# A change to a kernel

A Trainium2 kernel in raw Bass. Each change is traced through the code before it is run; then its result is given, and at the end why.

## The inputs

The reference program's inputs, by name, type and shape:

~~~text
x: float32 [8, 1024, 64]
adj: float32 [1024, 1024]
L0_gnn_H: float32 [1024, 64]
L0_gnn_W: float32 [64, 64]
L0_gnn_W_ind: float32 [64, 64]
L0_gnn_a_node: float32 [64]
L0_gnn_a_gn: float32 [64]
L0_gnn_a_ge: float32 [64]
L0_gnn_fcW: float32 [64, 128]
L0_gnn_fcb: float32 [128]
L0_gnn_av: float32 [128]
L1_gnn_Wh: float32 [8, 64, 128]
L1_gnn_bh: float32 [8, 128]
L1_gnn_W_out: float32 [1024, 64]
L1_gnn_b_out: float32 [64]
~~~

## The kernel

This version passes the check below. Parts that the changes do not touch are left out, as marked.

~~~python
# ... lines 1 to 3 stand in the diff
FP32, FP16, BF16, I32 = mybir.dt.float32, mybir.dt.float16, mybir.dt.bfloat16, mybir.dt.int32
ALU, ACT, AX = mybir.AluOpType, mybir.ActivationFunctionType, mybir.AxisListType
RMAX = bass.bass_isa.ReduceOp.max
P = 128
B = 8
N = 1024
F = 64
T = N // P
BP = B // 2
BF = B * F
E = 64
HEADS = 8
HID = 128
HALF = 512
WCOL = 2 * P + 2
MASKED = -1e30
XS = 64.0
PSC = 16384.0
GTOP = 4.0
# ... lines 23 to 28 stand in the diff
        sems = {}
        def s(name):
            if name not in sems:
                sems[name] = ctx.enter_context(nc.semaphore(name))
            return sems[name]
        def sb(name, shape, dt=FP32, c=ctx):
            return c.enter_context(nc.sbuf_tensor(name, shape, dt))
        ident = sb("ident", [P, P])
        ident16 = sb("ident16", [P, P], FP16)
        x1 = sb("x1", [P, B, T, F])
        adj_mask = sb("adj_mask", [P, T, N], BF16)
        g_hi = sb("g_hi", [P, HEADS, P], FP16)
        g_lo = sb("g_lo", [P, HEADS, P], FP16)
        fold16 = sb("fold16", [P, P], FP16)
        fold = sb("fold", [P, P])
        h_unit = sb("h_unit", [P, 1])
        h_inv = sb("h_inv", [P, 1])
        h_scale = sb("h_scale", [P, 1])
        z_scale = sb("z_scale", [P, 1])
        g_scale = sb("g_scale", [P, HEADS])
        w_out = sb("w_out", [P, HEADS, P])
        bh = sb("bh", [P, HEADS])
# ... lines 51 to 56 left out
        adjT = sb("adjT", [P, T, N], c=L0)
        x_t = sb("x_t", [P, BP, N], c=L0)
# ... lines 59 to 61 left out
        tmp_a = sb("tmp_a", [P, 2, N], c=L0)
        tmp_b = sb("tmp_b", [P, 2, N], c=L0)
# ... lines 64 to 70 left out
        node_block = sb("node_block", [P, P], c=L0)
# ... lines 72 to 81 left out
        h_top = sb("h_top", [P, F], c=L0)
# ... lines 83 to 87 left out
        mask_n = sb("mask_n", [P, T, E], c=L0)
# ... lines 89 to 113 left out
        ax = sb("ax", [P, B, N], FP16)
        x2 = sb("x2", [P, B, T, P], FP16)
        y_hi = sb("y_hi", [P, 2, N], FP16)
        y_lo = sb("y_lo", [P, 2, N], FP16)
        masked = sb("masked", [P, 2, N])
        probs = sb("probs", [P, 2, N])
# ... lines 120 to 125 stand in the diff
        osum = sb("osum", [P, 2, HALF])
        onorm = sb("onorm", [P, HALF])
        w2 = sb("w2", [P, P])
        zc = sb("zc", [P, 2, HALF])
        zm = sb("zm", [P, 2, HALF])
        cat = sb("cat", [P, HEADS, N])
        squares = [w[:].rearrange("p a n -> p (a n)").rearrange("p (b t f) -> p b t f", b=B // 2, f=F) for w in (masked, probs)]
        ps = ctx.enter_context(nc.psum_tensor("ps", [P, 8, HALF], FP32))
        def pair_in(q):
            return (tmp_a if q in (2, 3) else tmp_d)[:, q % 2, :]
# ... lines 136 to 153 left out
        def link(ins):
            chained[0] += 1
            ins.then_inc(s("dve_chain"), 1)
            nc.vector.wait_ge(s("dve_chain"), chained[0])
        def centre(tag, xs, mean):
            v = nc.vector
            link(v.tensor_reduce(mean, xs, axis=AX.X, op=ALU.add))
            link(v.tensor_scalar(mean, mean, 1.0 / F, None, ALU.mult))
            v.tensor_tensor(xs, xs, mean.unsqueeze(3).to_broadcast([P, xs.shape[1], xs.shape[2], F]), ALU.subtract).then_inc(s(tag + "centred"), 1)
        def variance(dve, tag, half, sq, var):
            v = nc.vector
            dve.wait_ge(s(tag + "square"), half + 1)
            link(v.tensor_reduce(var, sq, axis=AX.X, op=ALU.add))
            v.tensor_scalar(var, var, 1.0 / F, EPS, ALU.mult, ALU.add).then_inc(s(tag + "var"), 1)
        def deviation(dve, tag):
            dve.wait_ge(s(tag + "sqrt"), 1)
            link(nc.vector.reciprocal(ln_var[:], ln_var[:]))
        block = ctx.enter_context(nc.Block())
        @block.sync
        def _(sp):
            sp.dma_start(ident[:], a["consts"][:, 0:P]).then_inc(s("consts_in"), 16)
            sp.dma_start(tri[:], a["consts"][:, P:P + E]).then_inc(s("consts_in"), 16)
            sp.dma_start(slot_no[:], a["consts"][:, P + E:P + 2 * E]).then_inc(s("consts_in"), 16)
            for b in range(B):
# ... lines 178 to 184 stand in the diff
                    sp.wait_ge(s("deg_sum"), t - 1)
                sp.dma_start(tmp_d[:, t % 2, :], a["adj"][t * P:t * P + P, :]).then_inc(s(f"adj_in{t % 2}"), 16)
# ... lines 187 to 196 stand in the diff
            sp.wait_ge(s("out_stored"), 64)
        @block.scalar
        def _(act):
            act.dma_start(w_t[:], a["WT"]).then_inc(s("w_in"), 16)
# ... lines 201 to 203 left out
            for half in range(2):
                r = slice(half * F, half * F + F)
# ... lines 206 to 213 left out
            act.dma_start(bh[:], a["bhT"]).then_inc(s("wo_in"), 16)
# ... lines 215 to 218 left out
            for q in range(1, 2 * BP, 2):
                act.wait_ge(s("xt_made"), q + 1)
                act.activation(x_t[:, q // 2, HALF:N], ps[:, q % 4, :], ACT.Copy).then_inc(s("xt_out1"), 1)
            def degree(t):
# ... lines 223 to 225 left out
                act.activation(tmp_b[:, 1, :], tmp_d[:, t % 2, :], ACT.Copy, accum_out=deg[:, t:t + 1]).then_inc(s("deg_sum"), 1)
            for i in range(1, T * BP, 2):
# ... lines 228 to 230 left out
                act.activation(proj[:, i // BP, i % BP, :], ps[:, i % 4, 0:WCOL], ACT.Copy).then_inc(s("proj_out1"), 1)
            act.wait_ge(s("wh_in"), 32)
            for h in range(HEADS):
                if h:
                    act.wait_ge(s("w_square"), h)
                act.activation(tmp_b[:, 0, 0:F], w_all[:, h, 0:F], ACT.Square, accum_out=w_norm[:, h:h + 1]).then_inc(s("w_square"), 1)
# ... lines 237 to 240 left out
            for bp in range(BP):
# ... lines 242 to 244 left out
                act.activation(tmp_b[:, 0, :], tmp_a[:, 0, :], ACT.Exp, scale=-1.0, bias=edge_max[:, bp:bp + 1],
# ... lines 246 to 249 left out
                act.activation(tmp_c[:, 0, :], ps[:, 6:8, :], ACT.Copy).then_inc(s("edge_tr_out"), 1)
            act.wait_ge(s("aggt_out"), 1)
            act.activation(he_r[:], agg_t[:], ACT.Relu).then_inc(s("he_re"), 1)
            act.activation(he_e[:], agg_t[:], ACT.Exp).then_inc(s("he_re"), 1)
# ... lines 254 to 256 left out
            act.activation(tmp_b[:, 1, 0:BF], ps[:, 5, :], ACT.Tanh, bias=fc_b[:]).then_inc(s("he_tanh"), 1)
            def pair(js):
                for j in js:
# ... lines 260 to 262 left out
                    act.activation(tmp_c[:, j % 2, 0:HALF], ps[:, 4 + j % 2, :], ACT.Tanh, bias=fc_b[:]).then_inc(s("pair_tanh"), 1)
            pair(range(8))
            def slots(tag, start, end):
                act.sem_inc(s(tag + "exp"), 2)
                act.sem_inc(s(tag + "th"), 1)
                act.sem_inc(s(tag + "coef"), 1)
                def weights(m, u):
                    act.wait_ge(s(tag + "bl"), m + 1)
                    act.wait_ge(s(tag + "wgt"), m + 1)
                    act.activation(th[:], bl[:], ACT.Tanh, scale=0.5).then_inc(s(tag + "th"), 1)
                    act.wait_ge(s(tag + "sx"), m + 1)
                    act.wait_ge(s(tag + "vc"), 4 * m + 1)
                    act.activation(coef[:, u], sx[:], ACT.Exp).then_inc(s(tag + "coef"), 1)
# ... lines 276 to 282 stand in the diff
                    relu_exp(0, 0)
                def slot(m, u, last=False):
                    relu_exp(m, 1)
                    relu_exp(m, 2)
# ... lines 287 to 292 left out
                with act.Fori(0, (end - start) // 2 - 1) as pair:
                    for u in range(2):
                        slot(pair * 2 + u, u)
                for u in range(2):
                    slot(end - start - 2 + u, u, last=(u == 1))
# ... lines 298 to 308 left out
            pair(range(8, 32))
            act.wait_ge(s("pair_score"), 32)
            act.activation(tmp_b[0:16, 0, 0:HALF], ps[0:16, 7, :], ACT.Tanh, scale=0.5).then_inc(s("pair_th"), 1)
            layer_norm_act(act, "ln0_", [half_batches(g_sum, half) for half in range(2)], [half_batches(industry, half) for half in range(2)])
# ... lines 313 to 330 stand in the diff
                act.activation(osum[:, cc, :], ps[:, 6, :], ACT.Copy).then_inc(s("osum"), 1)
            def take_proj(v, cc, out_unit):
                act.wait_ge(s("projected"), 2 * v + cc + 2)
                act.wait_ge(s("cat"), 2 * v + cc + 1)
                act.nop(nofuse=True)
# ... lines 336 to 342 stand in the diff
                    act.wait_ge(s("scores"), 8 * (v - 1) + 1)
                act.nop(nofuse=True)
                act.activation(at(y_hi, v % 2, slice(cc * HALF, cc * HALF + HALF)), ps[:, 7, :], ACT.Copy).then_inc(s("y_hi"), 1)
            def take_h(q, cc):
                act.wait_ge(s("h_made"), 2 * q + cc + 3)
                act.nop(nofuse=True)
                act.activation(at(ax, q, slice(cc * HALF, cc * HALF + HALF)), ps[:, 7, :], ACT.Copy, scale=h_inv[:]).then_inc(s("h_hi"), 1)
            def take_back(b):
                act.wait_ge(s("h_t"), b + 1)
                act.activation(x2[:, b], ps[:, 7, :].bitcast(FP16), ACT.Copy).then_inc(s("h_x2"), 1)
            def unit(v, first=False, last=False, out_unit=False, h_batch=None, late=False, prev_out=None, next_out=None, back=()):
                prev_out = out_unit if prev_out is None else prev_out
                for t in range(T):
                    for t_back, b in back:
                        if t == t_back + 1:
                            take_back(b)
                    if t == 0 and late:
                        take_proj(v - 2, 1, out_unit)
                    if t == (1 if late else 0) and not first:
                        take_y(v, 1)
                    if t == 0 and not first:
                        take_sum(v - 1, 0)
                    if t == 3 and not first:
                        take_proj(v - 1, 0, prev_out)
                    if t == 4:
                        if not last:
                            take_y(v + 1, 0)
                        if not first:
                            take_sum(v - 1, 1)
                    if t in (5, 6) and h_batch is not None:
                        take_h(h_batch, t - 5)
                    if t == 7 and not first and h_batch is None:
                        take_proj(v - 1, 1, prev_out)
                    if t < 7:
                        exp(v, t + 1)
                    elif not last:
                        exp(v + 1, 0)
                    hi(v, t)
# ... lines 381 to 386 left out
            act.sem_inc(s("probs"), 2)
            act.sem_inc(s("osum"), 1)
            def take_x_t(b):
                act.wait_ge(s("xt16"), b + 1)
                act.activation(ax[:, b, :], ps[:, 4 + b % 2, :].bitcast(FP16), ACT.Copy).then_inc(s("ax"), 1)
# ... lines 392 to 401 left out
            with act.Fori(1, HEADS + 1) as v:
                unit(v)
            with act.Fori(1, B - 1) as q:
                unit(q * HEADS + 1, h_batch=q - 1)
                unit(q * HEADS + 2, late=True)
                with act.Fori(3, HEADS + 1) as j:
# ... lines 408 to 410 left out
            with act.Fori((B - 1) * HEADS + 3, B * HEADS - 1) as v:
                unit(v)
            v0 = B * HEADS
            unit(v0 - 1, next_out=True, back=((0, 0), (4, 1)))
            unit(v0, out_unit=True, prev_out=False, back=((0, 2), (4, 3)))
            unit(v0 + 1, out_unit=True, h_batch=B - 1, back=((0, 4),))
            unit(v0 + 2, out_unit=True, late=True, back=((4, 5),))
            unit(v0 + 3, out_unit=True, back=((0, 6), (4, 7)))
            with act.Fori(v0 + 4, v0 + B - 1) as v:
                unit(v, out_unit=True)
# ... lines 421 to 427 stand in the diff
                act.wait_ge(s("ln1_var"), half + 1)
                var = ln_var[:, 4 * T * half:4 * T * half + 4 * T]
                act.activation(var, var, ACT.Sqrt).then_inc(s("ln1_sqrt"), 1)
        @block.tensor
        def _(pe):
# ... lines 433 to 438 left out
            for q in range(2 * BP):
                if q >= 4:
                    pe.wait_ge(s(f"xt_out{q % 2}"), (q - 4) // 2 + 1)
                for i in range(4):
                    t = (q % 2) * 4 + i
                    last = nc.tensor.transpose(ps[:, q % 4, i * P:i * P + P],
                                               x_nat[:, t, q // 2 * 2:q // 2 * 2 + 2, :].rearrange("p b f -> p (b f)"), ident[:])
# ... lines 446 to 514 left out
            nc.tensor.matmul(ps[:, 6, :], av_all[:], tmp_b[:, 1, 0:BF], start=True, stop=True).then_inc(s("se_made"), 1)
# ... lines 516 to 544 left out
            def slots(tag, start, end):
                pe.sem_inc(s(tag + "diff"), 1)
# ... lines 547 to 563 left out
                def slot(m, u, last=False):
# ... lines 565 to 599 left out
            for i in range(4):
                last = nc.tensor.transpose(ps[:, 6, i * 16:i * 16 + 16], tmp_b[0:16, 1, i * P:i * P + P], ident[0:16, 0:16])
            last.then_inc(s("pair_wgt_t"), 1)
            def at(w, i, *rest):
                return w[(slice(None), i) + rest] if isinstance(i, int) else w[(slice(None), bass.ds(i, 1)) + rest].squeeze(1)
            def batch_of(v, out_unit):
                return v - B * HEADS if out_unit else v // HEADS
            def scores(v, t, out_unit):
                pe.wait_ge(s("masked"), 8 * v + t + 1)
                if t % 4 == 0:
                    pe.wait_ge(s("y_out"), 2 * v + t // 4 + 1)
                for part, y in enumerate((y_hi, y_lo)):
                    for c in range(2):
                        last = nc.tensor.matmul(ps[:, c, :], at(y, v % 2, slice(t * P, t * P + P)),
                                                at(ax, batch_of(v, out_unit), slice(c * HALF, c * HALF + HALF)),
                                                start=(part == 0), stop=(part == 1), skip_group_check=True)
# ... lines 616 to 633 stand in the diff
            def repeat_inverse(v, cc):
                pe.wait_ge(s("rinv"), 2 * v + cc + 3)
                for i in range(4):
                    last = nc.tensor.transpose(ps[:, 7, i * P:i * P + P], rinv[:, 4 * cc + i:4 * cc + i + 1].to_broadcast([P, P]), ident[:])
# ... lines 638 to 643 left out
            def make_y(v, cc, out_unit):
                x_t_parts = at(ax, batch_of(v, out_unit), slice(cc * HALF, cc * HALF + HALF))
                if out_unit:
                    nc.tensor.matmul(ps[:, 7, :], fold16[:], x_t_parts, start=True, stop=True).then_inc(s("y"), 1)
                else:
                    nc.tensor.matmul(ps[:, 7, :], at(g_hi, v % HEADS, slice(0, P)), x_t_parts, start=True, stop=False)
                    nc.tensor.matmul(ps[:, 7, :], at(g_lo, v % HEADS, slice(0, P)), x_t_parts, start=False, stop=True).then_inc(s("y"), 1)
            def make_h(q, cc):
                pe.wait_ge(s("cat"), 2 * HEADS * q + 2 * HEADS + cc + 1)
                for h in range(HEADS):
                    last = nc.tensor.matmul(ps[:, 7, :], w_out[:, h, :], cat[:, h, cc * HALF:cc * HALF + HALF], start=(h == 0), stop=(h == HEADS - 1))
                last.then_inc(s("h_made"), 1)
            def unit(v, first=False, last=False, out_unit=False, h_batch=None, late=False, prev_out=None, next_out=None, back=()):
                o = out_unit
                prev_out = o if prev_out is None else prev_out
                next_out = o if next_out is None else next_out
                for t in range(T):
                    if t < 7:
                        scores(v, t + 1, o)
                    elif not last:
                        scores(v + 1, 0, next_out)
                    if t >= 5:
# ... lines 666 to 672 stand in the diff
                    for t_back, b in back:
                        if t == t_back:
                            pe.wait_ge(s("y_out"), 2 * v + 2 + t // 4)
                            for m in range(T):
                                last_t = nc.tensor.transpose(ps[:, 7, :].bitcast(FP16)[:, m * P:m * P + P], ax[:, b, m * P:m * P + P], ident16[:])
# ... lines 678 to 692 left out
                    if t == 4 and h_batch is not None:
                        pe.wait_ge(s("y_out"), 2 * v + 3)
                        make_h(h_batch, 0)
                    if t == 5 and h_batch is not None:
                        pe.wait_ge(s("h_lo"), 2 * h_batch + 1)
                        make_h(h_batch, 1)
                    if t == (5 if h_batch is None else 6) and not first:
                        if h_batch is not None:
                            pe.wait_ge(s("h_lo"), 2 * h_batch + 2)
                        elif last:
# ... lines 703 to 716 left out
            pe.sem_inc(s("pT"), 2)
            pe.sem_inc(s("scores"), 1)
            pe.sem_inc(s("projected"), 1)
            pe.sem_inc(s("h_made"), 2)
            pe.sem_inc(s("pv"), 8)
            pe.sem_inc(s("rinv_rows"), 2)
# ... lines 723 to 753 left out
            v0 = B * HEADS
# ... lines 755 to 762 left out
            def output(b):
                pe.wait_ge(s("cat"), 2 * (v0 + b) + 4)
# ... lines 765 to 773 left out
            pe.wait_ge(s("masked"), 8 * v + 9)
# ... lines 775 to 790 left out
        def _(dve):
            v = nc.vector
            v.memset(w_block[:], 0.0).then_inc(s("w_block_zero"), 1)
            link(v.memset(node_block[:], 0.0))
            v.memset(ones[:], 1.0).then_inc(s("ones_made"), 1)
            dve.wait_ge(s("consts_in"), 48)
            v.tensor_copy(ident16[:], ident[:])
            for dup in range(2):
                v.tensor_tensor(fold[:, dup * F:dup * F + F], ident[:, 0:F], ident[:, F:P], ALU.add)
                v.tensor_tensor(fold16[:, dup * F:dup * F + F], ident[:, 0:F], ident[:, F:P], ALU.add)
            dve.wait_ge(s("wa_made"), 1)
            dve.wait_ge(s("w_block_zero"), 1)
# ... lines 803 to 811 stand in the diff
                v.tensor_copy(x_t[:, q // 2, 0:HALF], ps[:, q % 4, :]).then_inc(s("xt_out0"), 1)
            def mask_adj(t):
                dve.wait_ge(s(f"adj_in{t % 2}"), 16 * (t // 2 + 1))
                v.tensor_scalar(adj_mask[:, t, :], tmp_d[:, t % 2, :], 0.0, MASKED, ALU.is_equal, ALU.mult).then_inc(s("mask_made"), 1)
            for i in range(0, T * BP, 2):
                if i in (0, 4):
# ... lines 818 to 824 stand in the diff
            mask_adj(2)
            dve.wait_ge(s("cnt_made"), 1)
            v.scalar_tensor_tensor(tmp_a[0:E, 1, :], ps[0:E, 6:8, :].rearrange("p a b -> p (a b)"), 0.0, mask_t[0:E, :], ALU.is_equal, ALU.add).then_inc(s("eff_made"), 1)
            mask_adj(3)
            dve.wait_ge(s("rank_made"), 1)
            dve.wait_ge(s("eff_made"), 1)
            v.tensor_tensor(rank[:], ps[0:E, 6:8, :].rearrange("p a b -> p (a b)"), tmp_a[0:E, 1, :], ALU.mult).then_inc(s("rank_out"), 1)
            link(v.memset(max_all[:], 0.0))
# ... lines 833 to 839 stand in the diff
            link(v.tensor_tensor(mask_n[:], mask_n[:], node_empty[:].unsqueeze(2).to_broadcast([P, T, E]), ALU.add))
            link(v.tensor_scalar(mask_n[:], mask_n[:], -MASKED, MASKED, ALU.mult, ALU.add))
            mask_adj(5)
            mask_adj(6)
            def industry_mean(t):
                dve.wait_ge(s("ind_made"), t + 1)
                v.tensor_scalar(industry[:, t, :], ps[:, 2 + t % 2, :], deg[:, t:t + 1], None, ALU.mult).then_inc(s("ind_out"), 1)
            def scale_g():
                dve.wait_ge(s("g_made"), 1)
                gp = ps[:, 1, :].rearrange("p (h f) -> p h f", h=HEADS)
                v.tensor_reduce(g_abs[:], gp, axis=AX.X, op=ALU.max, apply_absolute_value=True).then_inc(s("g_abs"), 1)
                dve.wait_ge(s("g_max"), 1)
                v.tensor_scalar(g_max[:], g_max[:], 1.0 / GTOP, 1e-30, ALU.mult, ALU.max).then_inc(s("g_max"), 1)
                dve.wait_ge(s("g_max"), 2)
                link(v.reciprocal(g_inv[:], g_max[:]))
                v.tensor_scalar(g_scale[:], g_max[:], -1.0 / (XS * XS), None, ALU.mult)
                for dup in range(2):
                    link(v.tensor_tensor(g_hi[:, :, dup * F:dup * F + F], gp, g_inv[:].unsqueeze(2).to_broadcast([P, HEADS, F]), ALU.mult))
                gs = tmp_d[:, 0, 0:BF].rearrange("p (h f) -> p h f", h=HEADS)
                link(v.tensor_tensor(gs, gp, g_inv[:].unsqueeze(2).to_broadcast([P, HEADS, F]), ALU.mult))
                for dup in range(2):
                    v.tensor_tensor(g_lo[:, :, dup * F:dup * F + F], gs, g_hi[:, :, 0:F], ALU.subtract).then_inc(s("g_out"), 1)
                dve.wait_ge(s("w_norm"), 1)
                dve.wait_ge(s("wo_in"), 80)
                link(v.tensor_scalar(b_abs[:], bh[:], -1.0, None, ALU.mult))
                link(v.tensor_tensor(b_abs[:], b_abs[:], bh[:], ALU.max))
                link(v.scalar_tensor_tensor(w_norm[:], w_norm[:], float(F) ** 0.5, b_abs[:], ALU.mult, ALU.add))
                wa = tmp_c[:, 1, 0:HALF].rearrange("p (h f) -> p h f", h=HEADS)
                link(v.tensor_scalar(wa, w_out[:, :, 0:F], -1.0, None, ALU.mult))
                link(v.tensor_tensor(wa, wa, w_out[:, :, 0:F], ALU.max))
# ... lines 870 to 882 stand in the diff
                    dve.wait_ge(s("edge_exp"), bp)
                e_s = ps[:, 4:6, :].rearrange("p a b -> p (a b)")
                link(v.tensor_copy(tmp_a[:, 1, :], e_s))
                v.scalar_tensor_tensor(tmp_a[:, 1, :], e_s, 0.2, tmp_a[:, 1, :], ALU.mult, ALU.max).then_inc(s("edge_lk"), 1)
                dve.wait_ge(s("edge_lk"), bp + 1)
                v.tensor_tensor_reduce(out=tmp_a[:, 0, :], in0=tmp_a[:, 1, :], in1=edge_bias[:], scale=-1.0, scalar=3e38,
                                       op0=ALU.add, op1=ALU.min, accum_out=edge_max[:, bp:bp + 1]).then_inc(s("edge_masked"), 1)
                if bp == 0:
                    mask_adj(7)
                    dve.wait_ge(s("deg_sum"), T)
                    link(v.tensor_scalar(deg[:], deg[:], 1.0, None, ALU.max))
                    link(v.reciprocal(deg[:], deg[:]))
# ... lines 895 to 900 left out
                link(v.reciprocal(edge_inv[:, bp:bp + 1], edge_sum[:, bp:bp + 1]))
                industry_mean(2 * bp + 1)
                dve.wait_ge(s("agg_made"), bp + 1)
                for half in range(2):
                    r = slice(half * F, half * F + F)
                    v.tensor_scalar(agg[:, 2 * bp + half, :], ps[r, 0, bp * P + half * F:bp * P + half * F + F], edge_inv[r, bp:bp + 1], None, ALU.mult).then_inc(s("agg_out"), 1)
# ... lines 907 to 909 left out
            link(v.scalar_tensor_tensor(he_r[:], he_e[:], 1.0, he_r[:], ALU.min, ALU.add))
            v.tensor_scalar(he_r[:], he_r[:], -1.0, None, ALU.add).then_inc(s("he_made"), 1)
            dve.wait_ge(s("fc_in"), 80)
            link(v.memset(av_row[:], 0.0))
            v.tensor_scalar(av_row[:, 0, 15:16], av[:], -1.0, None, ALU.mult).then_inc(s("av_row"), 1)
            v.tensor_copy(av_row[:, 1, 15:16], av[:]).then_inc(s("av_row"), 1)
            v.tensor_copy(av_all[:], av[:].to_broadcast([P, P])).then_inc(s("av_all_made"), 1)
# ... lines 917 to 921 left out
            v.tensor_scalar(av_all[:], ident[:], -1.0, None, ALU.mult).then_inc(s("neg_ident"), 1)
# ... lines 923 to 934 left out
            def slots(tag, start, end):
                dve.sem_inc(s(tag + "extra_read"), 1)
                dve.sem_inc(s(tag + "wgt"), 1)
                dve.sem_inc(s(tag + "zw"), 2)
                dve.sem_inc(s(tag + "v"), 2)
# ... lines 940 to 945 left out
                def scores(m):
# ... lines 947 to 950 left out
                    v.tensor_tensor(bl[:].rearrange("p t (a b) -> p t a b", a=BP), ex[:, :, 0:8].rearrange("p t (a b) -> p t a b", a=BP), hn, ALU.add).then_inc(s(tag + "bl"), 1)
                    dve.wait_ge(s(tag + "coef"), m + 1)
                    v.tensor_tensor(sx[:], ex[:, :, 8:16], se_max[:], ALU.subtract).then_inc(s(tag + "extra_read"), 1)
                    v.tensor_scalar(vb[:], ex[:, :, 16:17].rearrange("p t a -> p (t a)"), -MASKED, MASKED, ALU.mult, ALU.add).then_inc(s(tag + "extra_read"), 1)
                    dve.wait_ge(s(tag + "extra_read"), 2 * m + 3)
                    v.tensor_tensor(sx[:], sx[:], vb[:].unsqueeze(2).to_broadcast([P, T, B]), ALU.add).then_inc(s(tag + "sx"), 1)
                def weight(m, u):
# ... lines 958 to 960 left out
                    v.tensor_scalar(wgt[:, u], th[:], -0.5, 0.5, ALU.mult, ALU.add).then_inc(s(tag + "wgt"), 1)
                def blend(m, u, c):
# ... lines 963 to 974 left out
                    v.tensor_tensor(zz, zz, proj[:, 2 * c:2 * c + 2, :, 0:P], ALU.add).then_inc(s(tag + "z"), 1)
                def elu(m, c):
# ... lines 977 to 979 left out
                    v.scalar_tensor_tensor(tmp_d[:, c % 2, :], tmp_c[:, c % 2, :], 1.0, tmp_b[:, c % 2, :], ALU.min, ALU.add).then_inc(s(tag + "v"), 1)
# ... lines 981 to 985 left out
                def slot(m, u, last=False):
# ... lines 987 to 1023 left out
            def g_mean(bp):
                gb = g_sum[:, :, bp * P:bp * P + P].rearrange("p t (b f) -> p t b f", b=2)
                link(v.tensor_tensor(gb, gb, coef_sum[:, :, 2 * bp:2 * bp + 2].unsqueeze(3).to_broadcast([P, T, 2, F]), ALU.mult))
                v.tensor_scalar(gb, gb, -1.0, None, ALU.add).then_inc(s("g_final"), 1)
# ... lines 1028 to 1033 left out
            v.tensor_scalar(tmp_b[0:16, 1, 0:HALF], tmp_b[0:16, 0, 0:HALF], 0.5, 0.5, ALU.mult, ALU.add).then_inc(s("pair_wgt"), 1)
# ... lines 1035 to 1040 left out
            link(v.tensor_tensor(d, d, wgt[:, 0, :, 0:4].unsqueeze(3).to_broadcast([P, T, 4, F]), ALU.mult))
            link(v.tensor_tensor(half_batches(industry, 0), x_nat[:, :, 0:4, :], d, ALU.add))
# ... lines 1043 to 1048 left out
            for half in range(2):
                v.tensor_tensor(x1[:, 4 * half:4 * half + 4, :, :].transpose([0, 2, 1, 3]), half_batches(industry, half),
                                by_batches(ln_var, half).unsqueeze(3).to_broadcast([P, T, 4, F]), ALU.mult).then_inc(s("x1_ready"), 1)
            def at(w, i, *rest):
                return w[(slice(None), i) + rest] if isinstance(i, int) else w[(slice(None), bass.ds(i, 1)) + rest].squeeze(1)
            def mask(v, t):
                dve.wait_ge(s("scores"), 8 * v + t + 2)
                dve.wait_ge(s("probs"), 8 * v + t + 1)
# ... lines 1057 to 1067 stand in the diff
                nc.vector.reciprocal(rinv[:, 4 * cc:4 * cc + 4], sums[:, 4 * cc:4 * cc + 4]).then_inc(s("rinv"), 1)
            def normalise(v, cc):
                dve.wait_ge(s("rinv_rows"), 2 * v + cc + 3)
                dve.wait_ge(s("osum"), 2 * v + cc + 2)
                dve.wait_ge(s("projected"), 2 * v + cc + 1)
                nc.vector.tensor_tensor(onorm[:], osum[:, cc, :], ps[:, 7, :], ALU.mult).then_inc(s("normed"), 1)
            def take_y(v, cc):
                half = slice(cc * HALF, cc * HALF + HALF)
                dve.wait_ge(s("y_hi"), 2 * v + cc + 1)
                nc.vector.tensor_tensor(at(y_lo, v % 2, half), ps[:, 7, :], at(y_hi, v % 2, half), ALU.subtract).then_inc(s("y_out"), 1)
            def take_h(q, cc):
                dve.wait_ge(s("h_hi"), 2 * q + cc + 1)
                half = slice(cc * HALF, cc * HALF + HALF)
                low = ax[F:P, q, half] if isinstance(q, int) else ax[F:P, bass.ds(q, 1), half].squeeze(1)
                nc.vector.scalar_tensor_tensor(low, ps[F:P, 7, :], h_inv[F:P, :], low, ALU.mult, ALU.subtract).then_inc(s("h_lo"), 1)
            def unit(v, first=False, last=False, out_unit=False, h_batch=None, late=False, prev_out=None, next_out=None, back=()):
                for t in range(T):
                    if t in (5, 6) and h_batch is not None:
                        take_h(h_batch, t - 5)
                    if t < 7:
                        mask(v, t + 1)
                    elif not last:
                        if not out_unit:
                            dve.wait_ge(s("masked"), 8 * v + 9)
                            following = h_scale[:] if next_out else g_scale[:, bass.ds((v + 1) % HEADS, 1)]
                            nc.vector.tensor_copy(cur_scale[:], following).then_inc(s("cur_scale"), 1)
                            dve.wait_ge(s("cur_scale"), v + 2)
                        mask(v + 1, 0)
                    if t == 1 and late:
                        take_y(v, 1)
                    early = {0: any(t_back == 0 for t_back, b in back), 4: h_batch is not None or any(t_back == 4 for t_back, b in back)}
                    if t == 0 and early[0]:
                        take_y(v, 1)
                    if t == 4 and early[4]:
                        take_y(v + 1, 0)
                    if t > 0:
                        lo(v, t - 1)
                    elif not first:
                        lo(v - 1, 7)
                    if t == 1 and not first:
                        normalise(v - 1, 0)
                    if t == (5 if h_batch is None else 6) and not first:
                        normalise(v - 1, 1)
                    if t == 0 and not first:
                        if not late and not early[0]:
                            take_y(v, 1)
                    if t == 2 and not first:
                        invert(v - 1, 1)
                    if t == 6:
                        invert(v, 0)
                    if t == 4 and not last and not early[4]:
                        take_y(v + 1, 0)
            dve.wait_ge(s("x1_ready"), 2)
            dve.sem_inc(s("lo"), 2)
            dve.sem_inc(s("masked"), 1)
            dve.sem_inc(s("rinv"), 2)
            dve.sem_inc(s("normed"), 2)
            def x_parts(b):
                nc.vector.tensor_scalar(x2[:, b, :, 0:F], x1[:, b], XS, None, ALU.mult).then_inc(s("x2"), 1)
                dve.wait_ge(s("x2"), 2 * b + 1)
                nc.vector.scalar_tensor_tensor(x2[:, b, :, F:P], x1[:, b], XS, x2[:, b, :, 0:F], ALU.mult, ALU.subtract).then_inc(s("x2"), 1)
# ... lines 1129 to 1151 left out
            v0 = B * HEADS
# ... lines 1153 to 1160 left out
            def add_output(b):
                dve.wait_ge(s("zo"), b + 1)
                nc.vector.tensor_tensor(x1[:, b], x1[:, b], ps[:, b % 2, :].rearrange("p (t f) -> p t f", f=F), ALU.add).then_inc(s("x1_done"), 1)
            def stats(w, half):
                return w[:, 4 * T * half:4 * T * half + 4 * T].rearrange("p (b t) -> p b t", t=T)
            def scale(half):
                dve.wait_ge(s("ln1_sqrt"), half + 1)
                link(nc.vector.reciprocal(stats(ln_var, half), stats(ln_var, half)))
                for q in range(2 * half, 2 * half + 2):
                    pair = x1[:, 2 * q:2 * q + 2]
                    inv = stats(ln_var, half)[:, 2 * (q % 2):2 * (q % 2) + 2]
                    nc.vector.tensor_tensor(pair, pair, inv.unsqueeze(3).to_broadcast([P, 2, T, F]), ALU.mult).then_inc(s("ln1_out"), 1)
# ... lines 1173 to 1191 left out
        def _(pool):
# ... lines 1193 to 1200 left out
            g.tensor_tensor(x_nat[:], x_nat[:], industry.rearrange("p t (b f) -> p t b f", b=B), ALU.add).then_inc(s("x_and_ind"), 1)
            g.memset(coef_sum[:], 0.0).then_inc(s("f_csum"), 1)
            def slots(tag, start, end):
                pool.sem_inc(s(tag + "vc"), 5)
                if tag == "s_":
                    pool.sem_inc(s(tag + "g"), 2)
                    pool.sem_inc(s(tag + "csum"), 1)
                def slot(m, u):
                    pool.wait_ge(s(tag + "coef"), m + 2)
                    pool.wait_ge(s(tag + "csum"), m + 1)
                    g.tensor_tensor(coef_sum[:], coef_sum[:], coef[:, u], ALU.add).then_inc(s(tag + "csum"), 1)
                    for c in range(4):
# ... lines 1213 to 1215 left out
                        g.tensor_tensor(vv, vv, coef[:, u, 2 * c:2 * c + 2, :].rearrange("p t b -> p (t b)").unsqueeze(2).to_broadcast([P, 2 * B, F]), ALU.mult).then_inc(s(tag + "vc"), 1)
# ... lines 1217 to 1219 left out
                        g.tensor_tensor(gg, gg, tmp_d[:, c % 2, :], ALU.add).then_inc(s(tag + "g"), 1)
                with pool.Fori(0, (end - start) // 2) as pair:
                    for u in range(2):
                        slot(pair * 2 + u, u)
# ... lines 1224 to 1234 left out
            for bp in range(BP):
                pool.wait_ge(s("g_final"), bp + 1)
                both = (slice(None), slice(None), slice(bp * P, bp * P + P))
                g.tensor_tensor(g_less_ind[both], g_sum[both], industry[both], ALU.subtract).then_inc(s("g_less_ind"), 1)
# ... lines 1239 to 1242 left out
            g.tensor_tensor(d, d, wgt[:, 0, :, 4:8].unsqueeze(3).to_broadcast([P, T, 4, F]), ALU.mult).then_inc(s("weighted"), 1)
            pool.wait_ge(s("weighted"), 1)
            g.tensor_tensor(half_batches(industry, 1), x_nat[:, :, 4:8, :], d, ALU.add).then_inc(s("blended"), 1)
            def leaky(v, cc, slot):
                pool.wait_ge(s("z"), 2 * v + cc + 1)
                pool.nop(nofuse=True)
                g.tensor_scalar(zm[:, cc, :], zc[:, cc, :], 0.0, -0.99, ALU.min, ALU.mult).then_inc(s("zm"), 1)
# ... lines 1250 to 1268 stand in the diff
    n = {k: np.asarray(v) for k, v in i.items()}
    consts = np.zeros((P, 2 * P), np.float32)
    consts[:, 0:P] = np.eye(P)
    consts[0:E, P:P + E] = np.triu(np.ones((E, E)))
    consts[:, P + E:P + 2 * E] = np.arange(1, E + 1)
    return {
        "consts": consts, "x": c(n["x"]), "adj": c(n["adj"]), "adjT": c(n["adj"].T),
        "H": c(n["L0_gnn_H"]), "HT": c(n["L0_gnn_H"].T), "W": c(n["L0_gnn_W"]), "WT": c(n["L0_gnn_W"].T),
# ... lines 1277 to 1281 left out
def kernel(**inputs):
    import concourse.bacc as _bacc
    from concourse.bass_utils import run_bass_kernel_spmd as _run
# ... lines 1285 to 1287 left out
    out = nc.dram_tensor("out", (B, N, F), FP32, kind="ExternalOutput").ap()
# ... lines 1289 to 1291 left out
~~~

## The check

Each version is built for the chip and then run in the instruction-level simulator with its race detector on. The run must end, and the outputs must be finite and agree with the reference within bounds. A version can fail by a data race, a semaphore race, a deadlock, NaN or inf, wrong values, a read of memory that it has not written, or a refusal by the build. The simulator fills memory that was never written with NaN and refuses most reads of bytes that still belong to an earlier tile.

## Change 1, to the kernel above

~~~diff
--- before.py
+++ after.py
@@ -1,3 +1,4 @@
+import math
 from contextlib import ExitStack
 import concourse.bass as bass
 from concourse import mybir
@@ -23,6 +24,9 @@
 HTOP = 30000.0
 EPS = 1e-5
 FAST_SLOTS = 10
+LOG_PSC = math.log(PSC)
+BY_DMA = {0: 0, 1: 1, 4: 2, 5: 3}
+BY_PE = {2: 0, 3: 1, 6: 2, 7: 3}
 def residual_graph_layers(nc, a, out):
     ctx = ExitStack()
     with ctx:
@@ -120,6 +124,9 @@
         pt_hi = sb("pt_hi", [P, 2, T, HALF], FP16)
         pt_lo = sb("pt_lo", [P, 2, T, HALF], FP16)
         neg_max = sb("neg_max", [P, 2])
+        shift = sb("shift", [P, 2])
+        d_hi = sb("d_hi", [P, 4, N], FP16)
+        d_lo = sb("d_lo", [P, 4, N], FP16)
         sums = sb("sums", [P, T])
         rinv = sb("rinv", [P, T])
         cur_scale = sb("cur_scale", [P, 1])
@@ -178,7 +185,7 @@
                 sp.dma_start(x_nat[:, :, b, :], a["x"][b].rearrange("(t p) f -> p t f", p=P)).then_inc(s("x_in"), 16)
             for half in range(2):
                 sp.dma_start(mask_t[half * E:half * E + E, :], a["HT"]).then_inc(s("ht_in"), 16)
-            sp.dma_start(mask_n[:], a["H"].rearrange("(t p) e -> p t e", p=P)).then_inc(s("hn_in"), 16)
+            sp.dma_start(mask_n[:], a["H"].rearrange("(t p) e -> p t e", p=P)).then_inc(s("ht_in"), 16)
             for t in range(T):
                 if t >= 2:
                     sp.wait_ge(s("mask_made"), t - 1)
@@ -187,10 +194,27 @@
             sp.wait_ge(s("x1_ready"), 2)
             for half in range(2):
                 sp.dma_start(w2[half * F:half * F + F, :], a["Wh"][0]).then_inc(s("w2_in"), 16)
+            def transposes(v, cc):
+                for d in range(2 * cc, 2 * cc + 2):
+                    t = 4 * cc + d % 2
+                    where = (slice(None), cc, slice(None), slice(t % 4 * P, t % 4 * P + P))
+                    sp.wait_ge(s("d_hi"), 4 * v + d + 1)
+                    sp.nop(nofuse=True)
+                    sp.dma_start_transpose(pt_hi[where], d_hi[:, d, :]).then_inc(s(f"turned{cc}"), 16)
+                    sp.wait_ge(s("d_lo"), 4 * v + d + 1)
+                    sp.nop(nofuse=True)
+                    sp.dma_start_transpose(pt_lo[where], d_lo[:, d, :]).then_inc(s(f"turned{cc}"), 16)
+            for cc in range(2):
+                transposes(0, cc)
             with sp.Fori(1, B * HEADS) as head:
+                for cc in range(2):
+                    transposes(head, cc)
                 sp.wait_ge(s("projected"), 2 * head + 1)
                 for half in range(2):
                     sp.dma_start(w2[half * F:half * F + F, :], a["Wh"][bass.ds(head % HEADS, 1)].rearrange("a f d -> (a f) d")).then_inc(s("w2_in"), 16)
+            with sp.Fori(B * HEADS, B * HEADS + B) as v:
+                for cc in range(2):
+                    transposes(v, cc)
             for q in range(4):
                 sp.wait_ge(s("ln1_out"), q + 1)
                 sp.dma_start(out[2 * q:2 * q + 2].rearrange("b (t p) f -> p b t f", p=P), x1[:, 2 * q:2 * q + 2]).then_inc(s("out_stored"), 16)
@@ -276,7 +300,7 @@
                 def relu_exp(m, c):
                     act.wait_ge(s(tag + "z"), 4 * m + c + 1)
                     act.wait_ge(s(tag + "v"), 4 * m + c + 1)
-                    act.activation(tmp_b[:, c % 2, :], tmp_a[:, c % 2, :], ACT.Relu).then_inc(s(tag + "relu"), 1)
+                    act.activation(tmp_b[:, c % 2, :], tmp_a[:, c % 2, :], ACT.Relu)
                     act.activation(tmp_c[:, c % 2, :], tmp_a[:, c % 2, :], ACT.Exp).then_inc(s(tag + "exp"), 1)
                 def prologue():
                     weights(0, 0)
@@ -313,18 +337,29 @@
             def at(w, i, *rest):
                 return w[(slice(None), i) + rest] if isinstance(i, int) else w[(slice(None), bass.ds(i, 1)) + rest].squeeze(1)
             def exp(v, t):
-                act.wait_ge(s("masked"), 8 * v + t + 2)
+                act.wait_ge(s("shift"), 8 * v + t + 1)
                 if t % 4 == 0:
                     act.wait_ge(s("rinv"), 2 * v + t // 4 + 1)
-                act.wait_ge(s("pT"), 8 * v + t + 1)
-                act.activation(probs[:, t % 2, :], masked[:, t % 2, :], ACT.Exp, scale=-1.0, bias=neg_max[:, t % 2:t % 2 + 1],
+                if t in (0, 1):
+                    act.wait_ge(s("pT"), 4 * v + t + 1)
+                elif t - 2 in BY_PE:
+                    act.wait_ge(s("pT"), 4 * v + BY_PE[t - 2] + 3)
+                else:
+                    act.wait_ge(s("d_lo"), 4 * v + BY_DMA[t - 2] + 1)
+                act.activation(probs[:, t % 2, :], masked[:, t % 2, :], ACT.Exp, scale=-1.0, bias=shift[:, t % 2:t % 2 + 1],
                                accum_out=sums[:, t:t + 1]).then_inc(s("probs"), 1)
             def hi(v, t):
-                if t % 4 == 0:
-                    act.wait_ge(s("pv"), 4 * (2 * v + t // 4) + 4)
-                act.wait_ge(s("pT"), 8 * v + t + 3)
+                if t in BY_DMA:
+                    d = BY_DMA[t]
+                    act.wait_ge(s("probs"), 8 * v + t + 3)
+                    if d % 2 == 0:
+                        act.wait_ge(s("pv"), 4 * (2 * v + t // 4) + 4)
+                    act.activation(d_hi[:, d, :], probs[:, t % 2, :], ACT.Copy).then_inc(s("d_hi"), 1)
+                    return
+                r = BY_PE[t]
+                act.wait_ge(s("pT"), 4 * v + r + 3)
                 act.activation(pt_hi[:, t // 4, :, t % 4 * P:t % 4 * P + P],
-                               ps[:, 2 + 2 * (t % 2):4 + 2 * (t % 2), :].rearrange("p a (m n) -> p (a m) n", n=P), ACT.Copy, scale=PSC).then_inc(s("hi"), 1)
+                               ps[:, 2 + 2 * (r % 2):4 + 2 * (r % 2), :].rearrange("p a (m n) -> p (a m) n", n=P), ACT.Copy).then_inc(s("hi"), 1)
             def take_sum(v, cc):
                 act.wait_ge(s("pv"), 4 * (2 * v + cc) + 12)
                 act.wait_ge(s("normed"), 2 * v + cc + 1)
@@ -336,7 +371,7 @@
                 if out_unit:
                     act.activation(zc[:, cc, :], ps[:, 7, :], ACT.Identity, scale=z_scale[:], bias=b_out[:]).then_inc(s("z"), 1)
                 else:
-                    act.activation(zc[:, cc, :], ps[:, 7, :], ACT.Identity, scale=1.0 / (XS * PSC), bias=bh[:, bass.ds(v % HEADS, 1)]).then_inc(s("z"), 1)
+                    act.activation(zc[:, cc, :], ps[:, 7, :], ACT.Identity, scale=1.0 / XS, bias=bh[:, bass.ds(v % HEADS, 1)]).then_inc(s("z"), 1)
             def take_y(v, cc):
                 act.wait_ge(s("y"), 2 * v + cc + 1)
                 if not isinstance(v, int) or v >= 2:
@@ -421,7 +456,8 @@
             unit(v0 + B - 1, last=True, out_unit=True)
             drain(v0 + B - 1, True)
             act.wait_ge(s("probs"), 8 * (v0 + B) + 2)
-            act.wait_ge(s("pT"), 8 * (v0 + B) + 2)
+            act.wait_ge(s("pT"), 4 * (v0 + B) + 2)
+            act.wait_ge(s("d_lo"), 4 * (v0 + B))
             for half in range(2):
                 act.wait_ge(s("ln1_centred"), half + 1)
                 act.activation(squares[half], x1[:, 4 * half:4 * half + 4], ACT.Square).then_inc(s("ln1_square"), 1)
@@ -616,18 +652,20 @@
                 last.then_inc(s("scores"), 1)
             def transpose(v, t):
                 pe.wait_ge(s("probs"), 8 * v + t + 3)
-                pe.wait_ge(s("lo"), 8 * v + t + 1)
+                r = BY_PE[t]
+                pe.wait_ge(s("lo"), 4 * v + r + 1)
                 for m in range(T):
-                    last = nc.tensor.transpose(ps[:, 2 + 2 * (t % 2) + m // 4, m % 4 * P:m % 4 * P + P], probs[:, t % 2, m * P:m * P + P], ident[:])
+                    last = nc.tensor.transpose(ps[:, 2 + 2 * (r % 2) + m // 4, m % 4 * P:m % 4 * P + P], probs[:, t % 2, m * P:m * P + P], ident[:])
                 last.then_inc(s("pT"), 1)
             def weigh(v, cc, part, out_unit):
                 if part == 0:
-                    pe.wait_ge(s("hi"), 4 * (2 * v + cc) + 4)
+                    pe.wait_ge(s("hi"), 2 * (2 * v + cc) + 2)
+                    pe.wait_ge(s(f"turned{cc}"), 64 * v + 64)
                     pe.wait_ge(s("osum"), 2 * v + cc + 1)
                 for m in (2 * part, 2 * part + 1):
                     nc.tensor.matmul(ps[:, 6, :], at(x2, batch_of(v, out_unit), m, slice(0, P)), pt_hi[:, cc, m, :], start=(m == 0), stop=False)
                 if part == 0:
-                    pe.wait_ge(s("lo"), 4 * (2 * v + cc) + 6)
+                    pe.wait_ge(s("lo"), 2 * (2 * v + cc) + 4)
                 for m in (2 * part, 2 * part + 1):
                     last = nc.tensor.matmul(ps[:, 6, :], at(x2, batch_of(v, out_unit), m, slice(0, P)), pt_lo[:, cc, m, :], start=False, stop=(m == T - 1))
                 last.then_inc(s("pv"), 1)
@@ -666,7 +704,8 @@
                         weigh(v, 0, t - 5, o)
                     elif not first:
                         weigh(v - 1, 0 if t == 0 else 1, 3 if t == 0 else t - 1, prev_out)
-                    transpose(v, t)
+                    if t in BY_PE:
+                        transpose(v, t)
                     if t == 0 and late:
                         pe.wait_ge(s("z"), 2 * (v - 1))
                         make_y(v, 1, o)
@@ -803,9 +842,8 @@
             for half in range(2):
                 r = slice(half * F, half * F + F)
                 v.tensor_copy(w_block[r, 2 * P + half:2 * P + half + 1], ps[r, 4, 1:2])
-                v.tensor_copy(node_block[r, half * F:half * F + F], ps[r, 4, 0:1].to_broadcast([F, F])).then_inc(s("wa_out"), 1)
+                link(v.tensor_copy(node_block[r, half * F:half * F + F], ps[r, 4, 0:1].to_broadcast([F, F])))
             dve.wait_ge(s("wb_in"), 64)
-            dve.wait_ge(s("wa_out"), 2)
             v.nop().then_inc(s("w_ready"), 1)
             for q in range(0, 2 * BP, 2):
                 dve.wait_ge(s("xt_made"), q + 1)
@@ -818,7 +856,7 @@
                     mask_adj(i // 4)
                 dve.wait_ge(s("proj_made"), i + 1)
                 v.tensor_copy(proj[:, i // BP, i % BP, :], ps[:, i % 4, 0:WCOL]).then_inc(s("proj_out0"), 1)
-            dve.wait_ge(s("ht_in"), 32)
+            dve.wait_ge(s("ht_in"), 48)
             v.tensor_scalar(mask_t[:], mask_t[:], 0.0, None, ALU.is_gt).then_inc(s("mask_t_made"), 1)
             dve.wait_ge(s("mask_t_made"), 1)
             link(v.tensor_scalar(edge_bias[:], mask_t[:], -MASKED, MASKED, ALU.mult, ALU.add))
@@ -833,7 +871,6 @@
             dve.wait_ge(s("rank_out"), 1)
             v.tensor_reduce(max_all[0:E, :], rank[:], axis=AX.X, op=ALU.max).then_inc(s("max_all"), 1)
             mask_adj(4)
-            dve.wait_ge(s("hn_in"), 16)
             link(v.tensor_scalar(mask_n[:], mask_n[:], 0.0, None, ALU.is_gt))
             link(v.tensor_reduce(node_cnt[:], mask_n[:], axis=AX.X, op=ALU.add))
             link(v.tensor_scalar(node_empty[:], node_cnt[:], 0.0, None, ALU.is_equal))
@@ -870,13 +907,12 @@
                 v.tensor_tensor(wa, wa, w_norm[:].unsqueeze(2).to_broadcast([P, HEADS, F]), ALU.mult).then_inc(s("w_abs"), 1)
             def scale_h():
                 dve.wait_ge(s("h_bound"), 1)
-                v.tensor_reduce(h_top[:], ps[:, 1, :].rearrange("p (h f) -> p f h", h=HEADS), axis=AX.X, op=ALU.add).then_inc(s("h_top"), 1)
-                dve.wait_ge(s("h_top"), 1)
+                link(v.tensor_reduce(h_top[:], ps[:, 1, :].rearrange("p (h f) -> p f h", h=HEADS), axis=AX.X, op=ALU.add))
                 link(v.tensor_reduce(h_unit[:], h_top[:], axis=AX.X, op=ALU.max))
                 link(v.tensor_scalar(h_unit[:], h_unit[:], 1.0 / HTOP, 1e-15, ALU.mult, ALU.max))
                 v.reciprocal(h_inv[:], h_unit[:])
                 v.tensor_scalar(h_scale[:], h_unit[:], h_unit[:], -1.0, ALU.mult, ALU.mult)
-                link(v.tensor_scalar(z_scale[:], h_unit[:], 1.0 / PSC, None, ALU.mult))
+                link(v.tensor_copy(z_scale[:], h_unit[:]))
             for bp in range(BP):
                 dve.wait_ge(s("edge_s"), bp + 1)
                 if bp:
@@ -1057,11 +1093,16 @@
                 nc.vector.nop(nofuse=True)
                 nc.vector.tensor_tensor_reduce(out=masked[:, t % 2, :], in0=ps[:, 0:2, :].rearrange("p a b -> p (a b)"), in1=adj_mask[:, t, :], scale=cur_scale[:],
                                                scalar=3e38, op0=ALU.add, op1=ALU.min, accum_out=neg_max[:, t % 2:t % 2 + 1]).then_inc(s("masked"), 1)
+                dve.wait_ge(s("masked"), 8 * v + t + 2)
+                nc.vector.tensor_scalar(shift[:, t % 2:t % 2 + 1], neg_max[:, t % 2:t % 2 + 1], LOG_PSC, None, ALU.add).then_inc(s("shift"), 1)
             def lo(v, t):
-                dve.wait_ge(s("hi"), 8 * v + t + 1)
+                if t in BY_DMA:
+                    return
+                r = BY_PE[t]
+                dve.wait_ge(s("hi"), 4 * v + r + 1)
                 where = (slice(None), t // 4, slice(None), slice(t % 4 * P, t % 4 * P + P))
-                nc.vector.scalar_tensor_tensor(pt_lo[where], ps[:, 2 + 2 * (t % 2):4 + 2 * (t % 2), :].rearrange("p a (m n) -> p (a m) n", n=P), PSC,
-                                               pt_hi[where], ALU.mult, ALU.subtract).then_inc(s("lo"), 1)
+                nc.vector.tensor_tensor(pt_lo[where], ps[:, 2 + 2 * (r % 2):4 + 2 * (r % 2), :].rearrange("p a (m n) -> p (a m) n", n=P),
+                                        pt_hi[where], ALU.subtract).then_inc(s("lo"), 1)
             def invert(v, cc):
                 dve.wait_ge(s("probs"), 8 * v + 4 * cc + 6)
                 dve.wait_ge(s("rinv_rows"), 2 * v + cc + 1)
@@ -1250,19 +1291,33 @@
                 pool.wait_ge(s("zm"), 2 * v + cc + 1)
                 where = cat[:, bass.ds(slot, 1), cc * HALF:cc * HALF + HALF].squeeze(1)
                 g.tensor_tensor(where, zc[:, cc, :], zm[:, cc, :], ALU.add).then_inc(s("cat"), 1)
+            def low_part(v, t):
+                d = BY_DMA[t]
+                pool.wait_ge(s("d_hi"), 4 * v + d + 1)
+                g.tensor_tensor(d_lo[:, d, :], probs[:, t % 2, :], d_hi[:, d, :], ALU.subtract).then_inc(s("d_lo"), 1)
+            def unit(v, prev=None):
+                for t in BY_DMA:
+                    low_part(v, t)
+                if prev is not None:
+                    b, slot = prev
+                    for cc in range(2):
+                        pool.wait_ge(s("h_made"), 2 * b + cc + 1)
+                        pool.wait_ge(s("cat"), 2 * (v - 1) + cc + 1)
+                        leaky(v - 1, cc, slot)
             pool.wait_ge(s("x1_ready"), 2)
             pool.sem_inc(s("cat"), 2)
-            with pool.Fori(0, B) as b:
+            unit(0)
+            with pool.Fori(0, B - 1) as b:
                 with pool.Fori(0, HEADS) as h:
-                    for cc in range(2):
-                        pool.wait_ge(s("h_made"), 2 * b + cc + 1)
-                        pool.wait_ge(s("cat"), 2 * (b * HEADS + h) + cc + 1)
-                        leaky(b * HEADS + h, cc, h)
-            pool.wait_ge(s("h_made"), 2 * B + 2)
-            with pool.Fori(0, B) as b:
-                for cc in range(2):
-                    pool.wait_ge(s("cat"), 2 * (B * HEADS + b) + cc + 1)
-                    leaky(B * HEADS + b, cc, b)
+                    unit(b * HEADS + h + 1, (b, h))
+            with pool.Fori(0, HEADS - 1) as h:
+                unit((B - 1) * HEADS + h + 1, (B - 1, h))
+            unit(B * HEADS, (B - 1, HEADS - 1))
+            with pool.Fori(0, B - 1) as b:
+                unit(B * HEADS + b + 1, (B, b))
+            for cc in range(2):
+                pool.wait_ge(s("cat"), 2 * (B * HEADS + B - 1) + cc + 1)
+                leaky(B * HEADS + B - 1, cc, B - 1)
 def _layout(i):
     import numpy as np
     c = np.ascontiguousarray
~~~

### Trace

1. Hunks in order:
   - `math`, `LOG_PSC`, `BY_DMA` (t 0,1,4,5 → d 0..3) and `BY_PE` (t 2,3,6,7 → r 0..3) are added.
   - New SBUF: `shift` [P,2], and `d_hi`, `d_lo` [P,4,N] FP16.
   - sync: the `mask_n` load moves to `ht_in`. `transposes` writes `pt_hi`/`pt_lo` by DMA and increments `turned0`/`turned1`.
   - scalar: the `relu` increment is dropped. `exp`, `hi`, the z scale and the tail waits change.
   - tensor: `transpose` runs only for `BY_PE`, on PSUM banks 2–5 chosen by r%2. `weigh` has new counts.
   - vector: `wa_out`, `hn_in` and `h_top` are replaced. `z_scale`, `mask` and `lo` change.
   - gpsimd: `low_part` writes `d_lo`, and the loops are rebuilt by unit.

2. Space. `d_hi` and `d_lo` add 4·1024·2 bytes each, 16384 together. The large persistent tensors printed are:
   - 42496 from `ident` through `w_out`;
   - 57344 for `ax`, `x2`, `y_hi`, `y_lo`, `masked`, `probs`;
   - 32768 for `pt_*`, then 16384 new;
   - 14848 for `osum` through `zm`, and 32768 for `cat`.

   The sum is 196608. The Trainium skill's SBUF page gives about 208 KiB usable, 212992 bytes, which leaves about 16 KiB for small tensors. Lines 51 to 56 are left out, so the total is not exact. L0 tensors must overlay these for the old version to fit. The new buffers are first written after the waits that follow `x1_ready`, as `pt_hi` was.

3. Can `exp` overwrite `probs` too early? `pT` starts at 2 and rises by 4 a unit.
   - v=0: t=0 and t=1 wait 1 and 2, which the seed supplies.
   - v=1: t=0 waits 5 = 2+3, which is r=2 (t=6 of unit 0). t=1 waits 6, which is r=3 (t=7).
   - t=2 and t=3 wait `d_lo` 4v+1 and 4v+2, meaning gpsimd has finished tiles 0 and 1.
   - t=4 and t=5 wait `pT` 4v+3 and 4v+4, the transposes of t=2 and 3.
   - t=6 and t=7 wait `d_lo` 4v+3 and 4v+4.

   The scalar engine's own read for `d_hi` precedes `d_lo`, since `pool.wait_ge(s("d_hi"), 4 * v + d + 1)` stands first. Each reuse has its reader's completion behind it.

4. Is `shift` ready and safe? `masked` is seeded with 1, so `dve.wait_ge(s("masked"), 8 * v + t + 2)` is met only by the current `mask`. `exp` waits `shift` 8v+t+1, unseeded, and so also sees `masked`. Rewriting slot t%2 follows `probs` 8v+t+1, which with seed 2 is exp(v,t-2). Both reads of the old slot are complete by then.

5. When may `d_hi[:, d]` be rewritten? For v=1, d=0, `hi` waits `pv` 4·2+4=12. The seed is 8 and four parts complete chunk (0,0), so 12 means all of weigh(0,0). That `weigh` waited `turned0` 64, which is four DMAs of 16, so both DMA reads and writes are done. d=1 follows on the same engine. d=2 waits `pv` 16, chunk (0,1), behind `turned1`. At v=71 the wait is 64·71+64=4608, the full total of 72 units. A partial count of a later unit cannot help, because the next unit's transposes sit behind this `pv`.

   `pt_hi` columns for t=0,1 come from DMA and t=2,3 from the scalar copy. The later copy follows the same `pv` wait in program order. `d_lo` rewriting passes `pv` → `d_hi` → gpsimd. These are completion semaphores, as the DMA page requires.

6. PE counts. `hi` rises by 2 per half, so 2(2v+cc)+2 is this half's second copy. `lo` is seeded 2: transposing r waits 4v+r+1, the `lo` for r-2, which frees its bank pair. `weigh` waits 2(2v+cc)+4, both low parts. `lo` on the vector engine waits `hi` 4v+r+1, so banks 2–5 pass TensorE → ScalarE → VectorE → TensorE without overlap.

7. Does the new gpsimd order deadlock? Unit v runs low parts 0,1,4,5, then leaky(v-1,0) and leaky(v-1,1).
   - Ordinary unit: `take_proj(v-1,0)` at t=3 needs cat(v-2,0), produced at the end of the preceding gpsimd unit. `take_proj(v-1,1)` at t=7 comes before low_part(v+1,0) is needed by exp(v+1,2).
   - Late case: unit 8b+1 has `h_batch`, and z(8b,1) arrives at t=0 of unit 8b+2, before that unit's `hi(v,0)`. leaky(8b,·) waits make_h(b-1,·), whose input cat(8b-1,·) was finished in gpsimd unit 8b. No loop closes.
   - Coverage: units 0; 1..56; 57..63; 64; 65..71; then leaky(71). All 72 low parts and leaky calls occur once. In the output loop `h_made` 2·8+1 and 2·8+2 protect the two halves of `cat` separately.

8. The sync queue interleaves w2 loads. At head, transposes(head,·) precede `projected` 2·head+1, which is project(head-1,1). Even in the late case that comes at t=7 of unit head. The loops cover 0, 1..63, 64..71.

9. Operands. `d_hi` is 2-byte, the destination is SBUF, partitions are 128, and the issuer is sync: legal by the DMA page. All transposes shown use that one queue, so the two-stream corruption does not arise. The block meaning needed is out[p,m,n]=in[n,128m+p], matching the PE version. The Trainium skill does not say how the builder orders a three-dimensional destination, so this stays open. gpsimd reads only SBUF.

10. Do the scales cancel? exp carries ln 16384, so `probs` and `sums` both carry PSC, peak 16384, inside FP16. `rinv` divides it out. z drops 1/PSC for heads (`1.0 / XS`) and for output (`z_scale` = `h_unit`). A fully masked row loses the shift in both numerator and sum alike. `tensor_tensor` in `lo` reads one PSUM input only.

11. Dropped semaphores. `ht_in` 48 counts all three loads before `mask_t` and `mask_n` are used. `link` replaces `wa_out` and `h_top` with completion waits. The `relu` increment goes, but `Exp` follows on the scalar engine, a strict FIFO, and carries `exp`. Lines 977 to 979, which hold `elu`'s waits, are left out, so a surviving wait on `relu` cannot be excluded or assumed. The tail waits `pT` 4·72+2 and `d_lo` 288 before `squares` reuses `probs`; those are the exact totals.

12. Weighing: no printed line breaks the order or the arithmetic. The riskiest new access is the DMA transpose into `pt_hi`, closed by `pe.wait_ge(s(f"turned{cc}"), 64 * v + 64)` ahead of the reads and by the `pv` wait in `hi` ahead of the rewrite. What remains is the block layout of the transpose and the unseen lines. The forecast is a pass.

Verdict before the run: it passes the check (chance of passing: 77 in 100).

### Result

The version passed the check. It also gave the right result on a Trainium2 chip.

## Why change 1 passed

A near version failed with a semaphore race:

~~~text
SemaphoreRace: Activation (I-804) waits for semaphore $111 t_hi >= 16, which can be met by SP (I-91) (incremented it to 16) and also by SP (I-95) (incremented it to 32): on hardware the wait may pass after either.
~~~

From that version to this one (the hunks that bear on the fault; 4 others are left out):

~~~diff
--- before.py
+++ after.py
@@ -126,6 +126,6 @@
         neg_max = sb("neg_max", [P, 2])
         shift = sb("shift", [P, 2])
-        d_hi = sb("d_hi", [P, 2, N], FP16)
-        d_lo = sb("d_lo", [P, 2, N], FP16)
+        d_hi = sb("d_hi", [P, 4, N], FP16)
+        d_lo = sb("d_lo", [P, 4, N], FP16)
         sums = sb("sums", [P, T])
         rinv = sb("rinv", [P, T])
@@ -200,9 +200,9 @@
                     where = (slice(None), cc, slice(None), slice(t % 4 * P, t % 4 * P + P))
                     sp.wait_ge(s("d_hi"), 4 * v + d + 1)
-                    if d % 2 == 0:
-                        sp.wait_ge(s("pv"), 4 * (2 * v + cc) + 4)
-                    sp.dma_start_transpose(pt_hi[where], d_hi[:, d % 2, :]).then_inc(s("t_hi"), 16)
-                    sp.wait_ge(s("d_lo"), 4 * v + d + 3)
-                    sp.dma_start_transpose(pt_lo[where], d_lo[:, d % 2, :]).then_inc(s("t_lo"), 16)
+                    sp.nop(nofuse=True)
+                    sp.dma_start_transpose(pt_hi[where], d_hi[:, d, :]).then_inc(s(f"turned{cc}"), 16)
+                    sp.wait_ge(s("d_lo"), 4 * v + d + 1)
+                    sp.nop(nofuse=True)
+                    sp.dma_start_transpose(pt_lo[where], d_lo[:, d, :]).then_inc(s(f"turned{cc}"), 16)
             for cc in range(2):
                 transposes(0, cc)
@@ -353,12 +353,9 @@
                     d = BY_DMA[t]
                     act.wait_ge(s("probs"), 8 * v + t + 3)
-                    if not isinstance(v, int) or 4 * v + d >= 2:
-                        act.wait_ge(s("t_hi"), 16 * (4 * v + d - 1))
-                    act.wait_ge(s("d_lo"), 4 * v + d + 1)
-                    act.activation(d_hi[:, d % 2, :], probs[:, t % 2, :], ACT.Copy).then_inc(s("d_hi"), 1)
+                    if d % 2 == 0:
+                        act.wait_ge(s("pv"), 4 * (2 * v + t // 4) + 4)
+                    act.activation(d_hi[:, d, :], probs[:, t % 2, :], ACT.Copy).then_inc(s("d_hi"), 1)
                     return
                 r = BY_PE[t]
-                if r % 2 == 0:
-                    act.wait_ge(s("pv"), 4 * (2 * v + t // 4) + 4)
                 act.wait_ge(s("pT"), 4 * v + r + 3)
                 act.activation(pt_hi[:, t // 4, :, t % 4 * P:t % 4 * P + P],
@@ -664,5 +661,5 @@
                 if part == 0:
                     pe.wait_ge(s("hi"), 2 * (2 * v + cc) + 2)
-                    pe.wait_ge(s("t_hi"), 32 * (2 * v + cc) + 32)
+                    pe.wait_ge(s(f"turned{cc}"), 64 * v + 64)
                     pe.wait_ge(s("osum"), 2 * v + cc + 1)
                 for m in (2 * part, 2 * part + 1):
@@ -1299,7 +1295,5 @@
                 d = BY_DMA[t]
                 pool.wait_ge(s("d_hi"), 4 * v + d + 1)
-                if not isinstance(v, int) or 4 * v + d >= 2:
-                    pool.wait_ge(s("t_lo"), 16 * (4 * v + d - 1))
-                g.tensor_tensor(d_lo[:, d % 2, :], probs[:, t % 2, :], d_hi[:, d % 2, :], ALU.subtract).then_inc(s("d_lo"), 1)
+                g.tensor_tensor(d_lo[:, d, :], probs[:, t % 2, :], d_hi[:, d, :], ALU.subtract).then_inc(s("d_lo"), 1)
             def unit(v, prev=None):
                 for t in BY_DMA:
~~~

The delicate place is reuse of the staging rows that DMA transposes read. Each transpose adds 16, and several are in flight together.

The near version had two rows (`d_hi[:, d % 2, :]`) and one counter, `t_hi`, for the transposes that read them. Before d=2 of unit 0, `act.wait_ge(s("t_hi"), 16 * (4 * v + d - 1))` waits for 16. The message says I-91 (count to 16) or I-95 (to 32) can meet it; likely these are the d=0 and d=1 transposes of `pt_hi`. The Trainium skill's DMA page gives the rule: engines finish independently, so increments of two DMAs sharing a semaphore can mix, and only the full count proves that the data landed.

Here four rows remove that mid-stream wait. `pe.wait_ge(s(f"turned{cc}"), 64 * v + 64)` waits for the whole sum of the four transposes of one half. None of the next unit's can add to it: their `d_hi` increments follow `act.wait_ge(s("pv"), 4 * (2 * v + t // 4) + 4)`. For v=1, cc=0 that is 12: seed 8 plus four parts of weigh(0,0), which began after `turned0` reached 64. The same chain protects `d_lo`, since gpsimd waits on `d_hi`.

The trace in hindsight. The forecast was right. Step 5 decided it: full sums per half, with the next unit's transposes behind `pv`. Its counts (12, 16, 64, 4608) recount correctly.

Step 7 is false in "All 72 low parts and leaky calls occur once": 72 units give 288 low parts, as step 11's `d_lo` total says, and 144 leaky calls. Its coverage of units 0 to 71 stands.

Step 9 left the transpose's block order open; the right values on the simulator and the chip settle it. Step 2's unseen small tensors are settled by the build. Step 11 could not see `elu`'s waits; the pass shows that dropping the `relu` increment did no harm in these runs.

To carry over. When engine copies become DMA transposes that share a semaphore, check that each wait asks for the sum of all transposes that can be in flight together on it, and that the next batch cannot start until that wait has passed or the transposes it counts have completed.
